# A change to a kernel

A Trainium2 kernel in Tile for eight cores. Each change is traced through the code before it is run; then its result is given, and at the end why.

## The inputs

From the reference program:

~~~python
kernel_name = 'mk_xattn_seq_d2_seqx_r4_21ef65'
~~~

The reference program's inputs, by name, type and shape, before any split over the cores:

~~~text
x: bfloat16 [4, 512, 320]
ctx_2048: bfloat16 [4, 1024, 512]
fside_S_0: bfloat16 [512]
L0_xattn_W_q: bfloat16 [320, 320]
L0_xattn_W_k: bfloat16 [512, 320]
L0_xattn_W_v: bfloat16 [512, 320]
L0_xattn_W_k_ip: bfloat16 [512, 320]
L0_xattn_W_v_ip: bfloat16 [512, 320]
L0_xattn_W_out: bfloat16 [320, 320]
L0_xattn_b_out: bfloat16 [320]
L1_xattn_Wq: bfloat16 [320, 320]
L1_xattn_Wk: bfloat16 [320, 512]
L1_xattn_Wv: bfloat16 [320, 512]
L1_xattn_Wk_ip: bfloat16 [320, 512]
L1_xattn_Wv_ip: bfloat16 [320, 512]
L1_xattn_Wo: bfloat16 [320, 320]
L1_xattn_bo: bfloat16 [320]
~~~

## The kernel

This version passes the check below. Lines that stand in the diff are not repeated here, as marked.

~~~python
import numpy as np
import ml_dtypes
import concourse.bass as bass
from concourse import mybir
ACT = mybir.ActivationFunctionType
ALU = mybir.AluOpType
# ... lines 7 to 258 stand in the diff
            nc.gpsimd.memset(onesf[:], 1.0)
            pn = mm_ps([128, NIP])
            for k in range(4):
                mmul(pn[:], onesf[:], sq[:, k, :], start=(k == 0), stop=(k == 3))
            n2 = wp.tile([128, NIP], F32, name="n2")
# ... lines 264 to 452 stand in the diff
~~~

## The check

Each version is built for the chip and then run in the instruction-level simulator with its race detector on. The run must end, and the outputs must be finite and agree with the reference within bounds. A version can fail by a data race, a semaphore race, a deadlock, NaN or inf, wrong values, a read of memory that it has not written, or a refusal by the build. The simulator fills memory that was never written with NaN and refuses most reads of bytes that still belong to an earlier tile. Tile gives a tile its slot at its first write; tiles of one tag take their slots in the order in which the code first writes them, while other ready work may be reordered; a deadlock over slots is found when the kernel is built.

## Change 1, to the kernel above

~~~diff
--- before.py
+++ after.py
@@ -7,252 +7,267 @@
 AX = mybir.AxisListType
 BF = mybir.dt.bfloat16
 F32 = mybir.dt.float32
-H, D, C, E, T, NQ = 20, 16, 320, 512, 1024, 256
+H, C, CH, E, T, NQ = 10, 320, 160, 512, 1024, 512
 NIP, TXT1 = 4, 77
+NT = 4
 GROUP = [list(range(8))]
-KT = [(0, 128), (128, 128), (256, 64)]
+KT = [(0, 112), (112, 112), (224, 96)]
+AB = ("core_a", "core_b")
 def input_shard_spec():
     return {
-        "x": (("core_a", "core_b"), "hbm", None),
-        "ctx_2048": (("core_a", "core_b"), None, None),
-        "fside_S_0": ("hbm",),
+        "x": (AB, None, None),
+        "ctx_2048": (AB, None, None),
+        "L0_xattn_W_q": (None, "hbm"),
+        "L0_xattn_W_k": (None, "hbm"),
+        "L0_xattn_W_v": (None, "hbm"),
+        "L0_xattn_W_k_ip": (None, "hbm"),
+        "L0_xattn_W_v_ip": (None, "hbm"),
+        "L0_xattn_W_out": ("hbm", None),
+        "L1_xattn_Wq": ("hbm", None),
+        "L1_xattn_Wk": ("hbm", None),
+        "L1_xattn_Wv": ("hbm", None),
+        "L1_xattn_Wk_ip": ("hbm", None),
+        "L1_xattn_Wv_ip": ("hbm", None),
+        "L1_xattn_Wo": (None, "hbm"),
     }
 def _consts():
     p = np.arange(128)
     ident = np.eye(128)
     par = np.stack([(p // 16) % 2 == 0, (p // 16) % 2 == 1], 1)
-    bdm = np.zeros((128, 3, H))
-    for j in range(3):
-        for r in range(128):
-            h = (j * 128 + r) // 16
-            if h < H:
-                bdm[r, j, h] = 1
-    bdv = np.zeros((128, C))
+    bd = np.zeros((128, 2, H))
+    for r in range(128):
+        if r < 32:
+            bd[r, 0, r // 16] = 1
+        bd[r, 1, 2 + r // 16] = 1
+    bdv = np.zeros((128, CH))
     for h in range(H):
         bdv[h * 4:h * 4 + 4, h * 16:h * 16 + 16] = 1
     rows = np.stack([p < 124, p < TXT1, p >= TXT1], 1)
-    return np.concatenate(
-        [ident, par, bdm.reshape(128, 60), bdv, rows], 1
-    ).astype(np.float32)
+    return np.concatenate([ident, par, bd.reshape(128, 2 * H), bdv, rows], 1).astype(ml_dtypes.bfloat16)
 def kernel(tc, ins, outs):
     nc = tc.nc
     out = outs[0]
     x = ins["x"][0]
     ctx = ins["ctx_2048"][0]
-    msk = ins["fside_S_0"]
     cst_np = _consts()
     NCST = cst_np.shape[1]
     cst_d = nc.inline_tensor(cst_np, "cst_tab")
+    mmul = nc.tensor.matmul
+    pid = nc.vector.partition_id()
+    pslot = nc.vector.snap((pid // 2) * 2, min_val=0, max_val=6)
     with (
         tc.sbuf_pool(name="const", bufs=1) as cp,
         tc.sbuf_pool(name="work", bufs=2) as wp,
-        tc.sbuf_pool(name="pp", bufs=3) as ppool,
+        tc.sbuf_pool(name="pp", bufs=2) as ppool,
         tc.psum_pool(name="ps", bufs=2) as ps,
     ):
-        xn = cp.tile([128, 2, C], BF, name="xn")
+        def load_w(name, src, eng, pad=96):
+            t = cp.tile([128, 4, pad + CH], BF, name=name)
+            eng.dma_start(out=t[:, :, pad:pad + CH], in_=src.rearrange("(k p) c -> p k c", p=128))
+            return t
+        def load_c(name, src, eng, pad):
+            n = src.shape[1]
+            t = cp.tile([112, 3, pad + n], BF, name=name)
+            eng.dma_start(out=t[:, 0:2, pad:], in_=src[0:224, :].rearrange("(k p) c -> p k c", p=112))
+            eng.dma_start(out=t[0:96, 2, pad:], in_=src[224:320, :])
+            return t
+        def load_80(name, src, eng):
+            t = cp.tile([80, 2, src.shape[1]], BF, name=name)
+            eng.dma_start(out=t[:], in_=src.rearrange("(k p) c -> p k c", p=80))
+            return t
+        cst = cp.tile([128, NCST], BF, name="cst")
+        nc.scalar.dma_start(out=cst[:], in_=cst_d[:, :])
+        xn = cp.tile([128, NT, C], BF, name="xn")
         nc.scalar.dma_start(out=xn[:], in_=x.rearrange("(t p) c -> p t c", p=128))
-        cst = cp.tile([128, NCST], F32, name="cst")
-        nc.scalar.dma_start(out=cst[:], in_=cst_d[:, :])
         ET = cp.tile([128, 4, T], BF, name="ET")
         for i in range(4):
             nc.sync.dma_start_transpose(
                 out=ET[:, :, i * 256:(i + 1) * 256], in_=ctx[i * 256:(i + 1) * 256, :])
-        def load_w(name, src, eng):
-            t = cp.tile([128, 4, C], BF, name=name)
-            eng.dma_start(out=t[:], in_=src.rearrange("(k p) c -> p k c", p=128))
-            return t
-        def load_c(name, src, eng):
-            t = cp.tile([128, 3, C], BF, name=name)
-            eng.dma_start(out=t[:, 0:2, :], in_=src[0:256, :].rearrange("(k p) c -> p k c", p=128))
-            eng.dma_start(out=t[0:64, 2, :], in_=src[256:320, :])
-            return t
+        wq0 = load_c("wq0", ins["L0_xattn_W_q"], nc.scalar, 96)
         wk0 = load_w("wk0", ins["L0_xattn_W_k"], nc.scalar)
-        wq0 = load_c("wq0", ins["L0_xattn_W_q"], nc.scalar)
-        wv0 = load_w("wv0", ins["L0_xattn_W_v"], nc.scalar)
+        wv0 = cp.tile([128, 4, CH + NIP], BF, name="wv0")
+        nc.scalar.dma_start(out=wv0[:, :, 0:CH], in_=ins["L0_xattn_W_v"].rearrange("(k p) c -> p k c", p=128))
         EN = cp.tile([128, 8, E], BF, name="EN")
         nc.gpsimd.memset(EN[96:128, 7, :], 0.0)
-        nc.scalar.dma_start(out=EN[:, 0:7, :], in_=ctx[0:896, :].rearrange("(c p) e -> p c e", p=128))
+        nc.scalar.dma_start(out=EN[:, 0:4, :], in_=ctx[0:512, :].rearrange("(c p) e -> p c e", p=128))
+        nc.scalar.dma_start(out=EN[:, 4:7, :], in_=ctx[512:896, :].rearrange("(c p) e -> p c e", p=128))
         nc.scalar.dma_start(out=EN[0:124, 7, :], in_=ctx[896:1020, :])
-        wki0 = load_w("wki0", ins["L0_xattn_W_k_ip"], nc.gpsimd)
-        wvi0 = load_w("wvi0", ins["L0_xattn_W_v_ip"], nc.gpsimd)
-        wo0 = load_c("wo0", ins["L0_xattn_W_out"], nc.gpsimd)
+        wk1 = cp.tile([128, 4, 256], BF, name="wk1")
+        wk1i = cp.tile([128, 4, 256], BF, name="wk1i")
+        wv1 = cp.tile([128, 4, 2, CH], BF, name="wv1")
+        nc.sync.dma_start_transpose(out=wk1[:, :, 96:256], in_=ins["L1_xattn_Wk"][:, :])
+        nc.sync.dma_start_transpose(out=wk1i[:, :, 96:256], in_=ins["L1_xattn_Wk_ip"][:, :])
+        nc.sync.dma_start_transpose(out=wv1[:, :, 0, :], in_=ins["L1_xattn_Wv"][:, :])
+        nc.sync.dma_start_transpose(out=wv1[:, :, 1, :], in_=ins["L1_xattn_Wv_ip"][:, :])
+        wki0 = load_w("wki0", ins["L0_xattn_W_k_ip"], nc.sync)
+        wvi0 = load_w("wvi0", ins["L0_xattn_W_v_ip"], nc.sync, 0)
+        wo0 = load_80("wo0", ins["L0_xattn_W_out"], nc.sync)
+        wq1n = load_80("wq1n", ins["L1_xattn_Wq"], nc.sync)
+        wo1n = load_c("wo1n", ins["L1_xattn_Wo"], nc.sync, 0)
         b0 = cp.tile([128, C], BF, name="b0")
-        nc.gpsimd.dma_start(out=b0[:], in_=ins["L0_xattn_b_out"][:].partition_broadcast(128))
+        nc.sync.dma_start(out=b0[:], in_=ins["L0_xattn_b_out"][:].partition_broadcast(128))
         b1 = cp.tile([128, C], BF, name="b1")
-        nc.gpsimd.dma_start(out=b1[:], in_=ins["L1_xattn_bo"][:].partition_broadcast(128))
-        mk = cp.tile([128, 2], BF, name="mk")
-        nc.gpsimd.dma_start(out=mk[:], in_=msk[:].rearrange("(t p) -> p t", p=128))
-        w1 = {}
-        for nm in ("Wk", "Wk_ip", "Wv", "Wv_ip"):
-            t = cp.tile([128, 4, C], BF, name="t" + nm)
-            nc.sync.dma_start_transpose(out=t[:], in_=ins["L1_xattn_" + nm][:, :])
-            w1[nm] = t
-        wq1n = load_c("wq1n", ins["L1_xattn_Wq"], nc.gpsimd)
-        wo1n = load_c("wo1n", ins["L1_xattn_Wo"], nc.gpsimd)
-        identb = cp.tile([128, 128], BF, name="identb")
-        nc.vector.tensor_copy(identb[:], cst[:, 0:128])
-        par = cst[:, 128:130]
-        bdm = cst[:, 130:190].rearrange("p (j h) -> p j h", j=3)
-        bdv = cst[:, 190:510]
-        rm124, rmt, rmi = cst[:, 510:511], cst[:, 511:512], cst[:, 512:513]
+        nc.sync.dma_start(out=b1[:], in_=ins["L1_xattn_bo"][:].partition_broadcast(128))
+        mk = cp.tile([128, NT], BF, name="mk")
+        nc.sync.dma_start(out=mk[:], in_=ins["fside_S_0"][:].rearrange("(t p) -> p t", p=128))
+        identb = cst[:, 0:128]
+        bd = cst[:, 130:150].rearrange("p (j h) -> p j h", j=2)
+        bdv = cst[:, 150:310]
+        msk = cp.tile([128, 5], F32, name="msk")
+        nc.vector.tensor_copy(msk[:, 0:2], cst[:, 128:130])
+        nc.vector.tensor_copy(msk[:, 2:5], cst[:, 310:313])
+        rm124, rmt, rmi = msk[:, 2:3], msk[:, 3:4], msk[:, 4:5]
+        halfc = cp.tile([128, H], F32, name="halfc")
+        nc.gpsimd.memset(halfc[:], -0.5)
+        warm = cp.tile([128, 1], F32, name="warm")
+        nc.scalar.activation(warm[:], halfc[:, 0:1], ACT.Exp)
         def mm_ps(shape, dt=F32):
-            return ps.tile(shape, dt, name="mm", tag="mm")
-        def s_ps(shape):
-            return ps.tile(shape, F32, name="s", tag="s")
+            return ps.tile(shape, dt, name="mm", tag="mm", bufs=2)
+        def s_ps():
+            return ps.tile([128, 2, 2, 128], F32, name="s", tag="s", bufs=4)
         def x_ps(shape):
-            return ps.tile(shape, F32, name="xx", tag="xx")
-        mmul = nc.tensor.matmul
-        def transpose_w(name, src):
-            dst = cp.tile([128, 3, C], BF, name=name)
-            for j, (o, n) in enumerate(KT):
-                pt = mm_ps([128, C], BF)
-                for i, (oi, m) in enumerate(KT):
-                    nc.tensor.transpose(pt[0:n, oi:oi + m], src[0:m, i, o:o + n], identb[0:m, 0:m])
-                nc.vector.tensor_copy(dst[0:n, j, :], pt[0:n, :])
-            return dst
-        xT = cp.tile([128, 3, NQ], BF, name="xT")
-        for j, (o, n) in enumerate(KT):
-            pt = mm_ps([128, NQ], BF)
-            for t in range(2):
-                nc.tensor.transpose(pt[0:n, t * 128:t * 128 + 128], xn[:, t, o:o + n], identb[:])
-            nc.vector.tensor_copy(xT[0:n, j, :], pt[0:n, :])
-        xb = cp.tile([128, 2, C], F32, name="xb")
-        for t in range(2):
-            nc.gpsimd.tensor_tensor(xb[:, t, :], xn[:, t, :], b0[:], ALU.add)
-        qT0 = cp.tile([128, 3, NQ], BF, name="qT0")
-        qbd0 = cp.tile([128, 3, 2, NQ], BF, name="qbd0")
-        for j, (o, n) in enumerate(KT):
-            pq = mm_ps([128, NQ])
-            for k, (ok, m) in enumerate(KT):
-                mmul(pq[0:n, :], wq0[0:m, k, o:o + n], xT[0:m, k, :], start=(k == 0), stop=(k == 2))
-            nc.vector.tensor_copy(qT0[0:n, j, :], pq[0:n, :])
-            for a in range(2):
-                nc.vector.tensor_scalar(qbd0[0:n, j, a, :], pq[0:n, :], par[0:n, a:a + 1], None, ALU.mult)
-        K0T = cp.tile([128, 3, T], BF, name="K0T")
-        K1T = cp.tile([128, 3, T], BF, name="K1T")
+            return ps.tile(shape, F32, name="xx", tag="xx", bufs=2)
         ev = [0]
         def evac(o_, i_):
             ev[0] += 1
-            if ev[0] % 2:
-                nc.scalar.copy(o_, i_)
-            else:
-                nc.vector.tensor_copy(o_, i_)
-        def vevac(o_, i_):
-            nc.vector.tensor_copy(o_, i_)
-        def kproj0(j, half, ev_=evac):
-            o, n = KT[j]
+            (nc.scalar.copy if ev[0] % 2 else nc.vector.tensor_copy)(o_, i_)
+        def rep(t, eng=nc.vector):
+            parts = [(t[:, :, :], 4)] if t.shape[1] == 4 else [(t[:, 0:2, :], 2), (t[0:96, 2:3, :], 1)]
+            for v, n in parts:
+                eng.tensor_copy(v[:, :, 0:96].rearrange("p k (r c) -> p k r c", r=3),
+                                v[:, :, 96:128].unsqueeze(2).broadcast_to([v.shape[0], n, 3, 32]))
+        rep(wq0)
+        rep(wk0)
+        xT = cp.tile([112, 3, NQ], BF, name="xT")
+        for j, (o, n) in enumerate(KT):
+            pt = mm_ps([128, NQ], BF)
+            for t in range(NT):
+                nc.tensor.transpose(pt[0:n, t * 128:t * 128 + 128], xn[:, t, o:o + n], identb)
+            evac(xT[0:n, j, :], pt[0:n, :])
+        qbd0 = cp.tile([128, 2, 2, NQ], BF, name="qbd0")
+        for j in range(2):
+            pq = mm_ps([128, NQ])
+            for k, (ok, m) in enumerate(KT):
+                mmul(pq[:], wq0[0:m, k, j * 128:j * 128 + 128], xT[0:m, k, :], start=(k == 0), stop=(k == 2))
+            nc.vector.tensor_scalar(qbd0[:, j, 0, :], pq[:], msk[:, 0:1], None, ALU.mult)
+            nc.scalar.activation(qbd0[:, j, 1, :], pq[:], ACT.Copy, scale=msk[:, 1:2])
+        K0T = cp.tile([128, 2, T], BF, name="K0T")
+        K1T = cp.tile([128, 2, T], BF, name="K1T")
+        def kproj0(j, half):
             pk = mm_ps([128, 512])
             for k in range(4):
-                mmul(pk[0:n, :], wk0[:, k, o:o + n], ET[:, k, half * 512:half * 512 + 512],
+                mmul(pk[:], wk0[:, k, j * 128:j * 128 + 128], ET[:, k, half * 512:half * 512 + 512],
                      start=(k == 0), stop=(k == 3))
-            ev_(K0T[0:n, j, half * 512:half * 512 + 512], pk[0:n, :])
+            evac(K0T[:, j, half * 512:half * 512 + 512], pk[:])
         def kproj1(j, half):
-            o, n = KT[j]
             pk = mm_ps([128, 512])
             st = 0
+            js = slice(j * 128, j * 128 + 128)
             if half == 0:
                 for k in range(4):
-                    mmul(pk[0:n, 0:TXT1], w1["Wk"][:, k, o:o + n], ET[:, k, 0:TXT1], start=(k == 0), stop=(k == 3))
+                    mmul(pk[:, 0:TXT1], wk1[:, k, js], ET[:, k, 0:TXT1], start=(k == 0), stop=(k == 3))
                 st = TXT1
             for k in range(4):
-                mmul(pk[0:n, st:512], w1["Wk_ip"][:, k, o:o + n], ET[:, k, half * 512 + st:half * 512 + 512],
+                mmul(pk[:, st:512], wk1i[:, k, js], ET[:, k, half * 512 + st:half * 512 + 512],
                      start=(k == 0), stop=(k == 3))
-            vevac(K1T[0:n, j, half * 512:half * 512 + 512], pk[0:n, :])
+            evac(K1T[:, j, half * 512:half * 512 + 512], pk[:])
         ipT = cp.tile([128, 4, NIP], BF, name="ipT")
-        nc.vector.tensor_copy(ipT[:], ET[:, :, 1020:1024])
         ET7 = cp.tile([128, 4, 128], BF, name="ET7")
-        nc.vector.tensor_copy(ET7[:, :, 0:124], ET[:, :, 896:1020])
-        nc.vector.memset(ET7[:, :, 124:128], 0.0)
         VX = cp.tile([128, 8, H, 21], BF, name="VX")
-        nc.gpsimd.memset(VX[:, :, :, 20:21], 1.0)
-        nc.gpsimd.tensor_scalar(VX[:, 7, :, 20:21], VX[:, 7, :, 20:21], rm124, None, ALU.mult)
         V1 = cp.tile([128, 8, H, 17], BF, name="V1")
         V1c = cp.tile([128, H, 2, 17], BF, name="V1c")
-        nc.gpsimd.memset(V1[:, :, :, 16:17], 1.0)
-        nc.gpsimd.memset(V1c[:, :, :, 16:17], 1.0)
-        nc.gpsimd.tensor_scalar(V1c[:, :, 0, 16:17], V1c[:, :, 0, 16:17], rmt, None, ALU.mult)
-        nc.gpsimd.tensor_scalar(V1c[:, :, 1, 16:17], V1c[:, :, 1, 16:17], rmi, None, ALU.mult)
-        def vproj0(c, ev_=evac):
-            pv = mm_ps([128, C + NIP])
+        def vprep():
+            nc.vector.tensor_copy(wv0[:, :, CH:CH + NIP], ET[:, :, 1020:1024])
+            nc.vector.tensor_copy(ipT[:], ET[:, :, 1020:1024])
+            nc.vector.tensor_copy(ET7[:, :, 0:124], ET[:, :, 896:1020])
+            nc.vector.memset(ET7[:, :, 124:128], 0.0)
+            nc.gpsimd.memset(VX[:, :, :, 20:21], 1.0)
+            nc.gpsimd.tensor_scalar(VX[:, 7, :, 20:21], VX[:, 7, :, 20:21], rm124, None, ALU.mult)
+            nc.gpsimd.memset(V1[:, :, :, 16:17], 1.0)
+            nc.gpsimd.memset(V1c[:, :, :, 16:17], 1.0)
+            nc.gpsimd.tensor_scalar(V1c[:, :, 0, 16:17], V1c[:, :, 0, 16:17], rmt, None, ALU.mult)
+            nc.gpsimd.tensor_scalar(V1c[:, :, 1, 16:17], V1c[:, :, 1, 16:17], rmi, None, ALU.mult)
+        def vproj0(c):
+            pv = mm_ps([128, CH + NIP])
             for k in range(4):
                 lt = ET7[:, k, :] if c == 7 else ET[:, k, c * 128:c * 128 + 128]
-                mmul(pv[:, 0:C], lt, wv0[:, k, :], start=(k == 0), stop=(k == 3))
-            for k in range(4):
-                lt = ET7[:, k, :] if c == 7 else ET[:, k, c * 128:c * 128 + 128]
-                mmul(pv[:, C:C + NIP], lt, ipT[:, k, :], start=(k == 0), stop=(k == 3))
-            ev_(VX[:, c, :, 0:16], pv[:, 0:C].rearrange("p (h d) -> p h d", h=H))
-            nc.vector.tensor_copy(VX[:, c, :, 16:20], pv[:, C:C + NIP].unsqueeze(1).broadcast_to([128, H, NIP]))
+                mmul(pv[:], lt, wv0[:, k, :], start=(k == 0), stop=(k == 3))
+            evac(VX[:, c, :, 0:16], pv[:, 0:CH].rearrange("p (h d) -> p h d", h=H))
+            nc.vector.tensor_copy(VX[:, c, :, 16:20], pv[:, CH:CH + NIP].unsqueeze(1).broadcast_to([128, H, NIP]))
         def vproj1(c):
-            pv = mm_ps([128, C])
-            for k in range(4):
-                mmul(pv[:], ET[:, k, c * 128:c * 128 + 128], w1["Wv_ip"][:, k, :], start=(k == 0), stop=(k == 3))
-            pvr = pv[:].rearrange("p (h d) -> p h d", h=H)
             if c == 0:
-                nc.vector.tensor_scalar(V1c[:, :, 1, 0:16], pvr, rmi, None, ALU.mult)
-                pv2 = mm_ps([128, C])
+                pv = mm_ps([128, 2, CH])
                 for k in range(4):
-                    mmul(pv2[:], ET[:, k, 0:128], w1["Wv"][:, k, :], start=(k == 0), stop=(k == 3))
-                nc.vector.tensor_scalar(V1c[:, :, 0, 0:16], pv2[:].rearrange("p (h d) -> p h d", h=H), rmt, None, ALU.mult)
+                    mmul(pv[:], ET[:, k, 0:128], wv1[:, k], start=(k == 0), stop=(k == 3))
+                for i, m in enumerate((rmt, rmi)):
+                    nc.vector.tensor_scalar(V1c[:, :, i, 0:16], pv[:, i].rearrange("p (h d) -> p h d", h=H), m, None, ALU.mult)
             else:
-                vevac(V1[:, c, :, 0:16], pvr)
-        for half in range(2):
-            kproj0(0, half)
-        def qk_exp(KTt, qbd, qoff, g):
-            j = g // 2
-            rts = [2 * (g % 2), 2 * (g % 2) + 1]
-            P = ppool.tile([128, 4, 2, 2, 2, 128], BF, name="P", tag="P")
-            for cpair in range(4):
-                s = s_ps([128, 2, 2, 2, 128])
-                for c in range(2):
-                    for r, rt in enumerate(rts):
-                        ch = cpair * 2 + c
-                        mmul(s[:, r, c, :, :],
-                             KTt[32 * rt:32 * rt + 32, j, ch * 128:ch * 128 + 128],
-                             qbd[32 * rt:32 * rt + 32, j, :, qoff:qoff + 128],
-                             start=True, stop=True)
-                nc.scalar.activation(P[:, cpair], s[:], ACT.Exp, scale=0.25)
-                yield None
-            yield P
-        def pv0_head(P, h, XX, st):
-            r, a = (h % 4) // 2, h % 2
+                pv = mm_ps([128, CH])
+                for k in range(4):
+                    mmul(pv[:], ET[:, k, c * 128:c * 128 + 128], wv1[:, k, 1, :], start=(k == 0), stop=(k == 3))
+                evac(V1[:, c, :, 0:16], pv[:].rearrange("p (h d) -> p h d", h=H))
+        def p_tiles(lay):
+            return [ppool.tile([128, 8, 2, 128], BF, name=f"P{lay}_{r}", tag=f"P{lay}_{r}") for r in range(5)]
+        def qk_block(KTt, qbd, qo, blk, Ps):
+            ss = [s_ps() for _ in range(4)]
+            j = 0 if blk == 0 else 1
+            for c in range(2):
+                for r in range(4):
+                    ch = 2 * r + c if blk == 0 else 2 * (blk - 1) + c
+                    mmul(ss[r][:, c], KTt[32 * r:32 * r + 32, j, ch * 128:ch * 128 + 128],
+                         qbd[32 * r:32 * r + 32, j, :, qo:qo + 128], start=True, stop=True)
+            for r in range(4):
+                dst = Ps[0][:, 2 * r:2 * r + 2] if blk == 0 else Ps[1 + r][:, 2 * blk - 2:2 * blk]
+                nc.scalar.activation(dst, ss[r][:], ACT.Exp, scale=0.25)
+        def pslice(Ps, h, ch):
+            return Ps[h // 2][:, ch, h % 2, :]
+        def pv0_head(Ps, h, XX, hx, st):
             u = mm_ps([128, 512])
             for ch in range(8):
-                lt = P[:, ch // 2, r, ch % 2, a, :]
+                lt = pslice(Ps, h, ch)
                 mmul(u[:], lt, EN[:, ch, :], start=(ch == 0), stop=(ch == 7))
-                mmul(XX[:, h, :], lt, VX[:, ch, h, :], start=(ch == 0), stop=(ch == 7), skip_group_check=True)
+                mmul(XX[:, hx, :], lt, VX[:, ch, h, :], start=(ch == 0), stop=(ch == 7), skip_group_check=True)
             nc.vector.bn_stats(st[:, h, :], u[:])
-        def pv1_head(P, h, O1):
-            r, a = (h % 4) // 2, h % 2
-            hh = h % 10
-            for ch in range(8):
-                lt = P[:, ch // 2, r, ch % 2, a, :]
-                if ch == 0:
-                    mmul(O1[:, hh, :, :], lt, V1c[:, h, :, :], start=True, stop=False, skip_group_check=True)
-                else:
-                    mmul(O1[:, hh, 1, :], lt, V1[:, ch, h, :], start=False, stop=(ch == 7), skip_group_check=True)
-        kibd = cp.tile([128, 3, H, NIP], BF, name="kibd")
-        vibd = cp.tile([80, C], BF, name="vibd")
+        def pv1(Ps, h, ch, O1, start, stop):
+            lt = pslice(Ps, h, ch)
+            if ch == 0:
+                mmul(O1[:, h, :, :], lt, V1c[:, h, :, :], start=start, stop=stop, skip_group_check=True)
+            else:
+                mmul(O1[:, h, 1, :], lt, V1[:, ch, h, :], start=start, stop=stop, skip_group_check=True)
+        kibd = cp.tile([128, 2, H, NIP], BF, name="kibd")
+        vibd = cp.tile([128, CH], BF, name="vibd")
         invn = cp.tile([128, NIP], F32, name="invn")
-        halfc = cp.tile([128, H], F32, name="halfc")
-        nc.gpsimd.memset(halfc[:], -0.5)
-        ones_b = cp.tile([128, 128], BF, name="ones_b")
-        nc.gpsimd.memset(ones_b[:], 1.0)
-        def ip_prep():
-            for j, (o, n) in enumerate(KT):
+        pipz = [cp.tile([128, 128], BF, name=f"pipz{t}") for t in range(NT)]
+        wq1 = cp.tile([112, 3, 256], BF, name="wq1")
+        wo1 = cp.tile([80, 2, C], BF, name="wo1")
+        xb = cp.tile([128, NT, C], F32, name="xb")
+        wkr = {}
+        def ip_prep0():
+            nc.gpsimd.memset(wki0[:, :, 0:96], 0.0)
+            for t in range(NT):
+                nc.gpsimd.memset(pipz[t][:], 0.0)
+            for t in range(NT):
+                nc.gpsimd.tensor_tensor(xb[:, t, :], xn[:, t, :], b0[:], ALU.add)
+        def ip_prep1():
+            for j in range(2):
                 pk = mm_ps([128, NIP])
                 for k in range(4):
-                    mmul(pk[0:n, :], wki0[:, k, o:o + n], ipT[:, k, :], start=(k == 0), stop=(k == 3))
-                kt = wp.tile([128, NIP], F32, name="kt")
-                nc.vector.tensor_copy(kt[0:n, :], pk[0:n, :])
+                    lt = wki0[:, k, 96:224] if j == 0 else wki0[:, k, 128:256]
+                    mmul(pk[:], lt, ipT[:, k, :], start=(k == 0), stop=(k == 3))
+                kt = wp.tile([128, NIP], BF, name="kt")
+                nc.vector.tensor_copy(kt[:], pk[:])
                 nc.vector.tensor_tensor(
-                    kibd[0:n, j], kt[0:n, :].unsqueeze(1).broadcast_to([n, H, NIP]),
-                    bdm[0:n, j, :].unsqueeze(2).broadcast_to([n, H, NIP]), ALU.mult)
-            iprep = wp.tile([128, 4, H, NIP], BF, name="iprep")
-            nc.vector.tensor_copy(iprep[:], ipT[:].unsqueeze(2).broadcast_to([128, 4, H, NIP]))
-            pv = mm_ps([80, C])
+                    kibd[:, j], kt[:].unsqueeze(1).broadcast_to([128, H, NIP]),
+                    bd[:, j, :].unsqueeze(2).broadcast_to([128, H, NIP]), ALU.mult)
+        def ip_prep2():
+            iprep = wp.tile([128, 4, 128], BF, name="iprep")
+            nc.vector.memset(iprep[:], 0.0)
+            nc.vector.tensor_copy(iprep[:, :, 0:40].rearrange("p k (h n) -> p k h n", h=H),
+                                  ipT[:].unsqueeze(2).broadcast_to([128, 4, H, NIP]))
+            pv = mm_ps([128, CH])
             for k in range(4):
-                mmul(pv[:], iprep[:, k].rearrange("p h n -> p (h n)"), wvi0[:, k, :], start=(k == 0), stop=(k == 3))
-            nc.vector.tensor_tensor(vibd[:], pv[:], bdv[0:80, :], ALU.mult)
+                mmul(pv[:], iprep[:, k], wvi0[:, k, :], start=(k == 0), stop=(k == 3))
+            nc.vector.tensor_tensor(vibd[:], pv[:], bdv, ALU.mult)
             sq = wp.tile([128, 4, NIP], F32, name="sq")
             nc.vector.tensor_tensor(sq[:], ipT[:], ipT[:], ALU.mult)
             onesf = wp.tile([128, 128], F32, name="onesf")
@@ -264,189 +279,212 @@
             nc.vector.tensor_scalar(n2[:], pn[:], 1e-24, None, ALU.max)
             nc.gpsimd.tensor_tensor(invn[:], n2[:], halfc[:, 0:NIP], ALU.pow)
             nc.vector.tensor_scalar(invn[:], invn[:], 0.5, None, ALU.mult)
-        x1s = []
-        qbd1s = []
-        def att_to_T(att, extra):
-            pt = mm_ps([128, 3, 128])
+        def w_prep_q():
             for j, (o, n) in enumerate(KT):
-                mmul(pt[0:n, j, :], att[:, o:o + n], identb[:], start=True, stop=(extra is None), skip_group_check=True)
-                if extra is not None:
-                    mmul(pt[0:n, j, :], extra[0][:, o:o + n], extra[1][:], start=False, stop=True, skip_group_check=True)
-            aT = wp.tile([128, 3, 128], BF, name="aT")
-            vevac(aT[:, 0:2, :], pt[:, 0:2, :])
-            vevac(aT[0:64, 2, :], pt[0:64, 2, :])
+                pt = mm_ps([128, CH], BF)
+                for i in range(2):
+                    nc.tensor.transpose(pt[0:n, i * 80:i * 80 + 80], wq1n[:, i, o:o + n], identb[0:80, 0:80])
+                nc.vector.tensor_copy(wq1[0:n, j, 96:256], pt[0:n, :])
+            rep(wq1)
+        def w_prep_o():
+            for i in range(2):
+                pt = mm_ps([128, C], BF)
+                for j, (o, n) in enumerate(KT):
+                    nc.tensor.transpose(pt[0:80, o:o + n], wo1n[0:n, j, i * 80:i * 80 + 80], identb[0:n, 0:n])
+                nc.vector.tensor_copy(wo1[:, i, :], pt[0:80, :])
+        x1s, qbd1s = {}, {}
+        def att_to_T(att, pipT):
+            pt = mm_ps([80, 2, 128])
+            for i in range(2):
+                mmul(pt[:, i, :], att[:, i * 80:i * 80 + 80], identb, start=True, stop=(pipT is None), skip_group_check=True)
+                if pipT is not None:
+                    mmul(pt[:, i, :], vibd[:, i * 80:i * 80 + 80], pipT[:], start=False, stop=True, skip_group_check=True)
+            aT = wp.tile([80, 2, 128], BF, name="aT")
+            nc.vector.tensor_copy(aT[:], pt[:])
             return aT
-        def finish0(t, XX, st):
+        def ip_scores(t):
             qo = t * 128
-            X = wp.tile([128, H, 21], F32, name="X")
-            nc.vector.tensor_copy(X[:], XX[:])
-            rz = wp.tile([128, H], F32, name="rz")
-            nc.vector.reciprocal(rz[:], X[:, :, 20])
-            att = wp.tile([128, C], BF, name="att")
-            nc.vector.tensor_tensor(att[:].rearrange("p (h d) -> p h d", h=H), X[:, :, 0:16],
-                                    rz[:].unsqueeze(2).broadcast_to([128, H, 16]), ALU.mult)
-            m2 = wp.tile([128, H, 2], F32, name="m2")
-            mean = st[:].rearrange("p h (a b) -> p h a b", a=2)[:, :, :, 1]
-            cv = st[:].rearrange("p h (a b) -> p h a b", a=2)[:, :, :, 2]
-            nc.vector.tensor_tensor(m2[:], mean, mean, ALU.mult)
-            nc.vector.scalar_tensor_tensor(m2[:], m2[:], 256.0, cv, ALU.mult, ALU.add)
-            n2 = wp.tile([128, H], F32, name="nu2")
+            pp_ = mm_ps([128, H, NIP])
+            n = 0
+            for j in range(2):
+                for a in range(2):
+                    mmul(pp_[:], qbd0[:, j, a, qo:qo + 128], kibd[:, j], start=(n == 0), stop=(n == 3))
+                    n += 1
+            sc = wp.tile([128, H, NIP], F32, name="ipsc")
+            nc.vector.tensor_scalar(sc[:], pp_[:], 0.25, None, ALU.mult)
+            return sc
+        def ip_piece(t, XX, st, sc, att, h0, h1):
+            n = h1 - h0
+            rz = wp.tile([128, n], F32, name=f"rz{h0}")
+            nc.vector.reciprocal(rz[:], XX[:, :, 20])
+            nc.vector.tensor_tensor(att[:, h0 * 16:h1 * 16].rearrange("p (h d) -> p h d", h=n), XX[:, :, 0:16],
+                                    rz[:].unsqueeze(2).broadcast_to([128, n, 16]), ALU.mult)
+            m2 = wp.tile([128, n, 2], F32, name=f"m2{h0}")
+            sv = st[:, h0:h1, :].rearrange("p h (a b) -> p h a b", a=2)
+            nc.vector.tensor_tensor(m2[:], sv[:, :, :, 1], sv[:, :, :, 1], ALU.mult)
+            nc.vector.scalar_tensor_tensor(m2[:], m2[:], 256.0, sv[:, :, :, 2], ALU.mult, ALU.add)
+            n2 = wp.tile([128, n], F32, name=f"nu2{h0}")
             nc.vector.tensor_tensor(n2[:], m2[:, :, 0], m2[:, :, 1], ALU.add)
             nc.vector.tensor_tensor(n2[:], n2[:], rz[:], ALU.mult)
             nc.vector.tensor_tensor(n2[:], n2[:], rz[:], ALU.mult)
             nc.vector.tensor_scalar(n2[:], n2[:], 1e-24, None, ALU.max)
-            rn = wp.tile([128, H], F32, name="rn")
-            nc.gpsimd.tensor_tensor(rn[:], n2[:], halfc[:], ALU.pow)
-            nc.vector.tensor_tensor(rn[:], rn[:], rz[:], ALU.mult)
-            pip_ps = mm_ps([128, H, NIP])
-            for j, (o, n) in enumerate(KT):
-                mmul(pip_ps[:], qT0[0:n, j, qo:qo + 128], kibd[0:n, j], start=(j == 0), stop=(j == 2))
-            f = wp.tile([128, H, NIP], F32, name="f")
-            nc.vector.tensor_tensor(f[:], X[:, :, 16:20], rn[:].unsqueeze(2).broadcast_to([128, H, NIP]), ALU.mult)
-            nc.vector.tensor_tensor(f[:], f[:], invn[:].unsqueeze(1).broadcast_to([128, H, NIP]), ALU.mult)
-            nc.vector.scalar_tensor_tensor(f[:], pip_ps[:], 0.25, f[:], ALU.mult, ALU.add)
-            mx = wp.tile([128, H], F32, name="mx")
+            rn = wp.tile([128, n], F32, name=f"rn{h0}")
+            nc.gpsimd.tensor_tensor(rn[:], n2[:], halfc[:, 0:n], ALU.pow)
+            f = wp.tile([128, n, NIP], F32, name=f"f{h0}")
+            nc.vector.tensor_tensor(f[:], XX[:, :, 16:20], rz[:].unsqueeze(2).broadcast_to([128, n, NIP]), ALU.mult)
+            nc.vector.tensor_tensor(f[:], f[:], invn[:].unsqueeze(1).broadcast_to([128, n, NIP]), ALU.mult)
+            nc.vector.tensor_tensor(f[:], f[:], rn[:].unsqueeze(2).broadcast_to([128, n, NIP]), ALU.mult)
+            nc.vector.tensor_tensor(f[:], f[:], sc[:, h0:h1, :], ALU.add)
+            mx = wp.tile([128, n], F32, name=f"mx{h0}")
             nc.vector.reduce_max(mx[:], f[:], axis=AX.X)
-            nc.vector.tensor_tensor(f[:], f[:], mx[:].unsqueeze(2).broadcast_to([128, H, NIP]), ALU.subtract)
+            nc.vector.tensor_tensor(f[:], f[:], mx[:].unsqueeze(2).broadcast_to([128, n, NIP]), ALU.subtract)
             nc.scalar.activation(f[:], f[:], ACT.Exp)
-            sm = wp.tile([128, H], F32, name="sm")
+            sm = wp.tile([128, n], F32, name=f"sm{h0}")
             nc.vector.reduce_sum(sm[:], f[:], axis=AX.X)
             nc.vector.reciprocal(sm[:], sm[:])
             nc.vector.tensor_scalar(sm[:], sm[:], mk[:, t:t + 1], None, ALU.mult)
-            pip = wp.tile([128, H, NIP], BF, name="pip")
-            nc.vector.tensor_tensor(pip[:], f[:], sm[:].unsqueeze(2).broadcast_to([128, H, NIP]), ALU.mult)
-            ptp = mm_ps([80, 128], BF)
-            nc.tensor.transpose(ptp[:], pip[:].rearrange("p h n -> p (h n)"), identb[:])
-            pipT = wp.tile([80, 128], BF, name="pipT")
-            vevac(pipT[:], ptp[:])
-            aT = att_to_T(att, (vibd, pipT))
+            nc.vector.tensor_tensor(pipz[t][:, h0 * 4:h1 * 4].rearrange("p (h n) -> p h n", h=n), f[:],
+                                    sm[:].unsqueeze(2).broadcast_to([128, n, NIP]), ALU.mult)
+        def finish0(t, att):
+            ptp = mm_ps([128, 128], BF)
+            nc.tensor.transpose(ptp[:], pipz[t][:], identb)
+            pipT = wp.tile([128, 128], BF, name="pipT")
+            nc.vector.tensor_copy(pipT[:], ptp[:])
+            aT = att_to_T(att, pipT)
             po = mm_ps([128, C])
-            for j, (o, n) in enumerate(KT):
-                mmul(po[:], aT[0:n, j, :], wo0[0:n, j, :], start=(j == 0), stop=(j == 2))
-            x1 = wp.tile([128, C], F32, name="x1")
-            nc.vector.tensor_tensor(x1[:], po[:], xb[:, t, :], ALU.add)
+            for i in range(2):
+                mmul(po[:], aT[:, i, :], wo0[:, i, :], start=(i == 0), stop=(i == 1))
+            pb = wp.tile([128, C], BF, name="pb")
+            nc.vector.tensor_copy(pb[:], po[:])
+            xch = wp.tile([128, 8, C], BF, name="xch")
+            with tc.collective(replica_groups=GROUP, shared_outs=[xch[:]], sems=1) as cc:
+                (recv,) = cc.sems
+                inc = cc.remote_dma_broadcast_einops(xch[:], pb[:], remote_sem=recv, repeat="R p f -> S p R f")
+                cc.wait_inc(recv, inc, acquire=[xch[:]])
+            x1 = wp.tile([128, C], F32, name="x1", bufs=3)
+            mine = xch[:, bass.ds(pslot, 2), :]
+            nc.vector.tensor_tensor(x1[:], mine[:, 0, :], xb[:, t, :], ALU.add)
+            nc.vector.tensor_tensor(x1[:], mine[:, 1, :], x1[:], ALU.add)
             x1b = wp.tile([128, C], BF, name="x1b")
             nc.vector.tensor_copy(x1b[:], x1[:])
-            nc.gpsimd.tensor_tensor(x1[:], x1[:], b1[:], ALU.add)
             ptx = mm_ps([128, 3, 128], BF)
             for j, (o, n) in enumerate(KT):
-                nc.tensor.transpose(ptx[0:n, j, :], x1b[:, o:o + n], identb[:])
-            x1T = wp.tile([128, 3, 128], BF, name="x1T")
-            vevac(x1T[:, 0:2, :], ptx[:, 0:2, :])
-            vevac(x1T[0:64, 2, :], ptx[0:64, 2, :])
-            qbd1 = wp.tile([128, 3, 2, 128], BF, name="qbd1")
-            pq = mm_ps([128, 3, 128])
-            for j, (o, n) in enumerate(KT):
+                nc.tensor.transpose(ptx[0:n, j, :], x1b[:, o:o + n], identb)
+            x1T = wp.tile([112, 3, 128], BF, name="x1T")
+            nc.vector.tensor_copy(x1T[:, 0:2, :], ptx[0:112, 0:2, :])
+            nc.vector.tensor_copy(x1T[0:96, 2, :], ptx[0:96, 2, :])
+            qbd1 = wp.tile([128, 2, 2, 128], BF, name="qbd1")
+            pq = mm_ps([128, 2, 128])
+            for j in range(2):
                 for k, (ok, m) in enumerate(KT):
-                    mmul(pq[0:n, j, :], wq1[0:m, k, o:o + n], x1T[0:m, k, :], start=(k == 0), stop=(k == 2))
+                    mmul(pq[:, j, :], wq1[0:m, k, j * 128:j * 128 + 128], x1T[0:m, k, :], start=(k == 0), stop=(k == 2))
             for a in range(2):
-                nc.vector.tensor_scalar(qbd1[:, 0:2, a, :], pq[:, 0:2, :], par[:, a:a + 1], None, ALU.mult)
-                nc.vector.tensor_scalar(qbd1[0:64, 2, a, :], pq[0:64, 2, :], par[0:64, a:a + 1], None, ALU.mult)
-            x1s.append(x1)
-            qbd1s.append(qbd1)
-        atts1 = {}
-        def norm1(t, O1, half):
-            if half == 0:
-                atts1[t] = wp.tile([128, C], BF, name="att1")
-            att = atts1[t]
-            rz = wp.tile([128, 10, 2], F32, name="rz1")
+                nc.vector.tensor_scalar(qbd1[:, :, a, :], pq[:], msk[:, a:a + 1], None, ALU.mult)
+            nc.gpsimd.tensor_tensor(x1[:], x1[:], b1[:], ALU.add)
+            x1s[t] = x1
+            qbd1s[t] = qbd1
+        every = cp.tile([128, NT, 8, C], BF, name="every")
+        def finish1(t, O1):
+            rz = wp.tile([128, H, 2], F32, name="rz1")
             nc.vector.reciprocal(rz[:], O1[:, :, :, 16])
-            o = wp.tile([128, 10, 2, 16], F32, name="o1")
-            nc.vector.tensor_tensor(o[:], O1[:, :, :, 0:16], rz[:].unsqueeze(3).broadcast_to([128, 10, 2, 16]), ALU.mult)
-            nc.vector.tensor_tensor(att[:, half * 160:half * 160 + 160].rearrange("p (h d) -> p h d", h=10),
-                                    o[:, :, 0, :], o[:, :, 1, :], ALU.add)
-        every = cp.tile([128, 2, 8, C], BF, name="every")
-        def finish1(t):
-            aT = att_to_T(atts1[t], None)
+            o = wp.tile([128, H, 2, 16], F32, name="o1")
+            nc.vector.tensor_tensor(o[:], O1[:, :, :, 0:16], rz[:].unsqueeze(3).broadcast_to([128, H, 2, 16]), ALU.mult)
+            att = wp.tile([128, CH], BF, name="att1")
+            nc.vector.tensor_tensor(att[:].rearrange("p (h d) -> p h d", h=H), o[:, :, 0, :], o[:, :, 1, :], ALU.add)
+            aT = att_to_T(att, None)
             po = mm_ps([128, C])
-            for j, (o, n) in enumerate(KT):
-                mmul(po[:], aT[0:n, j, :], wo1[0:n, j, :], start=(j == 0), stop=(j == 2))
+            for i in range(2):
+                mmul(po[:], aT[:, i, :], wo1[:, i, :], start=(i == 0), stop=(i == 1))
             ob = wp.tile([128, C], BF, name="ob")
-            nc.vector.tensor_tensor(ob[:], po[:], x1s[t][:], ALU.add)
+            nc.vector.scalar_tensor_tensor(ob[:], x1s[t][:], 0.5, po[:], ALU.mult, ALU.add)
             with tc.collective(replica_groups=GROUP, shared_outs=[every[:, t]], sems=1) as cc:
                 (recv,) = cc.sems
                 inc = cc.remote_dma_broadcast_einops(every[:, t], ob[:], remote_sem=recv, repeat="R p f -> S p R f")
                 cc.wait_inc(recv, inc, acquire=[every[:, t]])
-            nc.sync.dma_start(
-                out=out.rearrange("b (h t p) c -> t p (b h) c", h=2, t=2)[t], in_=every[:, t])
-        def layer0(t):
-            XX = x_ps([128, H, 21])
-            st = wp.tile([128, H, 6], F32, name="st")
-            gens = [qk_exp(K0T, qbd0, t * 128, g) for g in range(5)]
-            cur = None
-            for v in gens[0]:
-                yield
-                cur = v
-            for g in range(5):
-                nxt = iter(gens[g + 1]) if g < 4 else None
-                npv = None
-                for i in range(4):
-                    if nxt is not None:
-                        npv = next(nxt)
-                    pv0_head(cur, g * 4 + i, XX, st)
-                    yield
-                if nxt is not None:
-                    cur = next(nxt)
-            finish0(t, XX, st)
-            yield
-        def layer1(t):
-            O1 = None
-            gens = [qk_exp(K1T, qbd1s[t], 0, g) for g in range(5)]
-            cur = None
-            for v in gens[0]:
-                yield
-                cur = v
-            for g in range(5):
-                nxt = iter(gens[g + 1]) if g < 4 else None
-                for i in range(4):
-                    h = g * 4 + i
-                    if h % 10 == 0:
-                        O1 = x_ps([128, 10, 2, 17])
-                    if nxt is not None:
-                        next(nxt)
-                    pv1_head(cur, h, O1)
-                    if h % 10 == 9:
-                        norm1(t, O1, h // 10)
-                    yield
-                if nxt is not None:
-                    cur = next(nxt)
-            finish1(t)
-            yield
-        def drain(g):
-            for _ in g:
-                pass
-        fill = []
+            fin = wp.tile([128, 4, C], BF, name="fin")
+            ev4 = every[:, t].rearrange("p (b h) c -> p b h c", h=2)
+            if t < NT - 1:
+                nc.gpsimd.tensor_tensor(fin[:], ev4[:, :, 0, :], ev4[:, :, 1, :], ALU.add)
+            else:
+                nc.vector.tensor_tensor(fin[:], ev4[:, :, 0, :], ev4[:, :, 1, :], ALU.add)
+            nc.sync.dma_start(out=out.rearrange("b (t p) c -> t p b c", t=NT)[t], in_=fin[:])
+        P0 = {0: p_tiles(0)}
+        P1 = {}
+        kproj0(0, 0)
+        kproj0(0, 1)
+        qk_block(K0T, qbd0, 0, 0, P0[0])
+        kproj0(1, 0)
+        qk_block(K0T, qbd0, 0, 1, P0[0])
+        vprep()
+        kproj0(1, 1)
         for c in range(8):
             vproj0(c)
-        for j in (1, 2):
-            for half in range(2):
-                fill.append(lambda j=j, half=half: kproj0(j, half, vevac))
-        fill.append(ip_prep)
-        wq1 = None
-        wtr = {}
-        fill.append(lambda: wtr.__setitem__("q", transpose_w("wq1", wq1n)))
-        fill.append(lambda: wtr.__setitem__("o", transpose_w("wo1", wo1n)))
-        for j in range(3):
-            for half in range(2):
-                fill.append(lambda j=j, half=half: kproj1(j, half))
-        for c in range(8):
-            fill.append(lambda c=c: vproj1(c))
-        gA = layer0(0)
-        n = 0
-        for _ in gA:
-            n += 1
-            if fill and n > 1:
-                fill.pop(0)()
-            if len(fill) and "q" in wtr:
-                wq1 = wtr["q"]
-            if "o" in wtr:
-                wo1 = wtr["o"]
-        for f in fill:
-            f()
-        gB = layer0(1)
-        g1 = layer1(0)
-        for i, _ in enumerate(gB):
-            if i >= 5:
-                next(g1, None)
-        drain(g1)
-        drain(layer1(1))
+            if c in (1, 3, 5):
+                qk_block(K0T, qbd0, 0, 2 + c // 2, P0[0])
+        ip_prep0()
+        rep(wk1, nc.gpsimd)
+        rep(wk1i, nc.gpsimd)
+        fills = {
+            2: [ip_prep1], 3: [ip_prep2], 4: [w_prep_q, w_prep_o],
+            5: [lambda: kproj1(0, 0), lambda: kproj1(0, 1)],
+            6: [lambda: kproj1(1, 0), lambda: kproj1(1, 1)],
+            7: [lambda: vproj1(0), lambda: vproj1(1), lambda: vproj1(2)],
+            8: [lambda: vproj1(3), lambda: vproj1(4), lambda: vproj1(5)],
+            9: [lambda: vproj1(6), lambda: vproj1(7)],
+        }
+        def l1_pv_all(t):
+            O1 = x_ps([128, H, 2, 17])
+            for h in range(H):
+                for ch in range(8):
+                    pv1(P1[t], h, ch, O1, ch == 0, ch == 7)
+            finish1(t, O1)
+        for t in range(NT):
+            st = wp.tile([128, H, 6], F32, name="st")
+            att = wp.tile([128, CH], BF, name="att")
+            if t + 1 < NT:
+                P0[t + 1] = p_tiles(0)
+            XX = None
+            for i in range(H):
+                if i < 4 or i == 9:
+                    if t + 1 < NT:
+                        qk_block(K0T, qbd0, (t + 1) * 128, i if i < 4 else 4, P0[t + 1])
+                elif 1 <= t < NT - 1:
+                    if i == 4:
+                        P1[t - 1] = p_tiles(1)
+                    qk_block(K1T, qbd1s[t - 1], 0, i - 4, P1[t - 1])
+                if i == 0:
+                    XX, h0 = x_ps([128, 6, 21]), 0
+                if i == 6:
+                    XX, h0 = x_ps([128, 4, 21]), 6
+                pv0_head(P0[t], i, XX, i - h0, st)
+                if t == 0:
+                    for f in fills.get(i, []):
+                        f()
+                if i == 4:
+                    sc = ip_scores(t)
+                if i == 5:
+                    ip_piece(t, XX, st, sc, att, 0, 6)
+                if i == 9:
+                    ip_piece(t, XX, st, sc, att, 6, 10)
+                if i == 2 and t >= 2:
+                    l1_pv_all(t - 2)
+            finish0(t, att)
+        t = NT - 2
+        P1[t] = p_tiles(1)
+        for blk in range(5):
+            qk_block(K1T, qbd1s[t], 0, blk, P1[t])
+        l1_pv_all(t)
+        t = NT - 1
+        P1[t] = p_tiles(1)
+        O1 = x_ps([128, H, 2, 17])
+        for blk in range(5):
+            qk_block(K1T, qbd1s[t], 0, blk, P1[t])
+            if blk == 0:
+                for h in range(2):
+                    for ch in range(8):
+                        pv1(P1[t], h, ch, O1, h == 0 and ch == 0, False)
+            else:
+                for h in range(2, H):
+                    for ch in (2 * blk - 2, 2 * blk - 1):
+                        pv1(P1[t], h, ch, O1, False, blk == 4 and h == H - 1 and ch == 7)
+        finish1(t, O1)
~~~

### Trace

1. The diff, hunk by hunk.
   - Constants and shard spec: heads are now split over `hbm` (H=10, CH=160), each core takes NQ=512 queries, and `KT` becomes 112/112/96.
   - `_consts`: a bf16 table of 128+2+20+160+3 = 313 columns.
   - Loads: padded `wq0`, `wk0`, `wki0`, `wk1`, `wk1i`; `wv0` with 4 extra columns; `load_80`; a `pslot` register on vector.
   - PSUM tags: `mm` 2, `s` 4, `xx` 2. `pp` now holds ten tags of bufs 2.
   - `rep`, `kproj*`, `vproj*`, `qk_block`, `pv0_head`, `pv1` use new layouts.
   - `ip_prep*`, `w_prep_*`, `ip_piece`, `finish0` (with a new collective into `xch`), `finish1` (a sum of two halves into `fin`).
   - The schedule: four query tiles, layer 1 lagging, and a last tile whose chunks accumulate in an interleaved order.

2. PSUM space. An `s` tile is 2·2·128·4 = 2048 B, one bank. The largest `mm` tile is 512 fp32, one bank. `XX` is 6·21·4 = 504 B, `O1` 10·34·4 = 1360 B. Banks: 2+4+2 = 8. It fits exactly.

3. SBUF, in bytes per partition, each tile rounded to 32.
   - Const: `cst` 640, `xn` 2560, `ET` 8192, `wq0` 1536, `wk0` 2048, `wv0` 1312, `EN` 8192, total 24480. With `wk1`, `wk1i`, `wv1` (6656): 31136. With `wki0`, `wvi0`, `wo0`, `wq1n`, `wo1n` (6848): 37984. With `b0`, `b1` and the small tiles (1440): 39424. With `xT`, `qbd0`, `K0T`, `K1T` (15360): 54784. With `ipT`, `ET7`, `VX`, `V1`, `V1c` (7840): 62624. With `kibd`, `vibd`, `invn`, `pipz`, `wq1`, `wo1`, `xb` (9472): 72096. With `every` (20480): 92576.
   - `pp`: 5·2 tags · 2 slots · 4096 = 81920.
   - Work, per slot: `kt` through `n2` 1664, `aT` 512, `ipsc` 160, the `ip_piece` temporaries 576, `st` 256, `att` 320, `pipT` 256, `pb` 640, `xch` 5120, `x1b` 640, `x1T` 768, `qbd1` 1024, `rz1` 96, `o1` 1280, `att1` 320, `ob` 640, `fin` 2560, total 16832. Twice is 33664, plus `x1` 3·1280 = 3840, giving 37504.
   - Sum 212000. The Trainium skill's SBUF page gives 224−16 KiB, about 208 KiB. It fits with about 800 B to spare, a margin that a further reservation could consume.

4. Padded weights: is a pad column read unwritten? `rep(wq0)` and `rep(wk0)` fill columns 0:96 from 96:128. `wq0` has three k-rows, and `rep` handles `t[0:96, 2:3, :]` apart, matching the load and `m`=96. `wk1` and `wk1i` get `rep(..., nc.gpsimd)` before `kproj1`. `wki0` is read at 96:224 and 128:256 only, both loaded. `wq1` is written at `[0:n, j, 96:256]`, then `rep`. The transposed loads start at byte 192 or 320 of a row, multiples of 32, and 160 rows is a multiple of 16. Closed.

5. Head layout. Block j=0 of `wq0`/`wk0` is four copies of heads 0–1; j=1 is columns 128:256, heads 2–9. `qk_block` with blk 0 uses row group r for chunks 2r and 2r+1 and stores to `Ps[0][:, 2*r:2*r+2]`. Blk 1–4 use group r as heads 2+2r, 3+2r, chunks 2(blk−1)+c, stored to `Ps[1 + r]`. `pslice` reads `Ps[h // 2][:, ch, h % 2, :]`: h=7 gives Ps[3], r=2, heads 6–7, a=1. This agrees with the 16-row parity masks. All eight chunks are written: blk 0 gives r=0..3, the others blk=1..4.

6. Do concurrent row tiles share a bank? The PSUM page makes different row tiles in one bank a collision. Here `ss[r]` is one tile per row group, so four banks; both writes into `ss[r]` come from the same r. Closed.

7. Accumulation. In `pv0_head` each head's chain into `XX` finishes before the next `start` clears the bank's bits. In the last tile `start` is set only at h=0, ch=0. That clears the whole bank over all four quadrants; h=1 and h=2..9 then find clear bits at ch=0 and overwrite, as the PSUM page allows for disjoint columns. Ch 1..7 add to `O1[:, h, 1, :]`. Blk 1 gives ch 0,1 and blk 4 gives ch 6,7, with the stop at h=9, ch=7. `att_to_T` finishes i=0 before i=1 starts. Right values.

8. IP terms. `kibd` j=0 keeps only rows 0–31 through `bd[r, 0, r // 16]`, so the replicas in `qbd0` count once; j=1 maps row r to head 2+r//16. Summing a=0,1 restores q. `iprep` is zeroed past column 40, so `vibd` rows 40+ are 0, and `pipz` columns 40+ are memset to 0 before `ip_piece`. No unwritten operand. `vproj0` takes its extra columns from `wv0[:, :, CH:CH + NIP]`, written by `vprep` before the first call. The two reciprocal factors in `f` equal the removed `rn*rz`.

9. Order of writers. At t=0 the fills put `ip_prep1` at i=2, `ip_prep2` at 3 and `w_prep_*` at 4, before `ip_scores` (i=4), `ip_piece` (i=5) and `finish0(0)`. K1T is done at i=6, first read at t=1, i=4. V1 is done at i=9, first read at t=2. `qbd1s[0]` exists at t=1. Initial blocks: blk 1 needs K0T chunks 0–1, from `kproj0(1, 0)`; blks 2–4 follow at c=1,3,5, after `kproj0(1, 1)`.

10. Slots. P0[2] is first written at t=1, after the t=0 readers of P0[0]. P1[2] comes after `l1_pv_all(0)`. `x1`, bufs 3: the fourth, at `finish0(3)`, needs `x1s[0]` freed by `finish1(0)`, coded at t=2. `qbd1` tile 2 needs tile 0's readers, at t=1. `xx`: at t=2, i=2, XX and O1 hold two slots; O1 is freed in `finish1` before the i=6 tile. No cycle appears.

11. New collective. `xch` is [128, 8, C], the form used for `every[:, t]`. `mine = xch[:, bass.ds(pslot, 2), :]` with pslot in {0,2,4,6} ends at 8 at most, and the register is snapped on vector, where both reads run. The old output order `(b h)` puts hbm innermost, so ranks 2b and 2b+1 are the pair. Could t=2 overwrite a peer's slot 0 still being read? `shared_outs=[xch[:]]` declares it to the collective, whose ready signals peers wait for; its internals are not printed. Every core issues the same order. `acquire=[xch[:]]` puts the reads after the wait.

12. Output. `ob` = 0.5·x1 + po, and `ev4[:, :, 0] + ev4[:, :, 1]` gives x1 + both partials, with b1 added once through x1. `x1b` is copied before b1 is added. `fin` is [128,4,320], matching the rearranged `out`. GpSimd touches only SBUF here; two-input vector ops take at most one PSUM input (`po`, `XX`, `O1`, `pv`).

13. Weighing. No certain fault was met. The riskiest new access is the dynamic read of the reused `xch`, closed by `cc.wait_inc(recv, inc, acquire=[xch[:]])` and `shared_outs`. Next is the SBUF margin of about 800 bytes, which could become a refusal by the build. The forecast is a pass.

Verdict before the run: it passes the check (chance of passing: 79 in 100).

### Result

The version passed the check.

## Why change 1 passed

A near version read memory that it had not written, or went out of bounds:

~~~text
concourse.bass_interp.WorkerFailure: Worker process crashed during simulation: 1 (exit code 1), 2 (exit code 1), 3 (exit code 1), 4 (exit code 1), 5 (exit code 1), 6 (exit code 1), 7 (exit code 1), 8 (exit code 1)
Worker 1 raised RuntimeError: Attempt to read data for sbuf tensor wq0_117 (id: 9) accessed memory that's partially uninitialized
(The other workers' errors are in this exception's `raised`, and on stderr.)
~~~

From that version to this one:

~~~diff
--- before.py
+++ after.py
@@ -133,8 +133,8 @@
             (nc.scalar.copy if ev[0] % 2 else nc.vector.tensor_copy)(o_, i_)
         def rep(t, eng=nc.vector):
-            n = t.shape[1]
-            p = t.shape[0]
-            eng.tensor_copy(t[:, :, 0:96].rearrange("p k (r c) -> p k r c", r=3),
-                            t[:, :, 96:128].unsqueeze(2).broadcast_to([p, n, 3, 32]))
+            parts = [(t[:, :, :], 4)] if t.shape[1] == 4 else [(t[:, 0:2, :], 2), (t[0:96, 2:3, :], 1)]
+            for v, n in parts:
+                eng.tensor_copy(v[:, :, 0:96].rearrange("p k (r c) -> p k r c", r=3),
+                                v[:, :, 96:128].unsqueeze(2).broadcast_to([v.shape[0], n, 3, 32]))
         rep(wq0)
         rep(wk0)
~~~

The easiest place to break is the replication of padded weight columns. `load_c` allocates `[112, 3, pad + n]`, but its third k-row is loaded only by `eng.dma_start(out=t[0:96, 2, pad:], in_=src[224:320, :])`, so no load writes partitions 96 to 111 of k=2. The near version's `rep` took `p = t.shape[0]` and copied all 112 partitions of all three k-rows. Its run stopped with "sbuf tensor wq0_117 ... partially uninitialized", and `rep(wq0)` is the reader: only `rep` differs, and the matmuls, the other readers of `wq0`, take `wq0[0:m, k, ...]`.

Here `rep` splits a three-row tile into `(t[:, 0:2, :], 2)` and `(t[0:96, 2:3, :], 1)`, which match the loads. The query matmul then takes `wq0[0:m, k, ...]` with m=96 at k=2, so the unwritten rows stay unread. The same split serves `wq1`, whose third row is also evacuated only for `0:n` with n=96. `wk0`, `wk1` and `wk1i` have four full k-rows of 128 partitions and take the first branch. The deciding rule is the check's own: a read of bytes never written, by a copy such as the one in `rep`, is refused.

The reads of the new `xch` exchange are ordered because `acquire=[xch[:]]` makes this core's later reads wait for the count; `cc.wait_inc` itself executes nothing.

On a chip. No chip run of this version is shown, and a pass in the simulator leaves that open.

The trace in hindsight. Step 4 decided it: it set the split `t[0:96, 2:3, :]` against the 96-row load, the fault of the near version. Step 3's totals hold. Recounted at 32-byte padding: `ipT` 32, `ET7` 1024, `VX` 3360, `V1` 2720, `V1c` 680 padded to 704, in all 7840, so that sum stands. `wq1` 1536, `wo1` 1280, `xb` 5120, `pipz` 1024, `vibd` 320, `kibd` 160, `invn` 32 give 9472, which also stands. Step 4's list of start bytes leaves out byte 0, that of `wv1[:, :, 0, :]`, which is also a multiple of 32. The pass settles step 3's narrow margin, the slot order of step 10 and, in the simulator, the peer overwrite left open in step 11.

To carry over. When a weight is tiled with a shorter last k-row and a helper then copies inside the tile, compare the helper's partition range for that row with the range the load wrote, not with the tile's shape.
